# A change to a kernel

A Trainium2 kernel in Tile for eight cores. Each change is traced through the code before it is run; then its result is given, and at the end why.

## The inputs

From the reference program:

~~~python
kernel_name = 'mk_flamingo_gated_d2_seqx_r8_d5ba0e'
~~~

The reference program's inputs, by name, type and shape, before any split over the cores:

~~~text
x: bfloat16 [32, 64, 512]
ctx_4096: bfloat16 [32, 64, 512]
g_xattn: bfloat16 [2]
g_ffn: bfloat16 [2]
L0_xattn_Wq: bfloat16 [64, 64]
L0_xattn_bq: bfloat16 [64]
L0_xattn_Wk: bfloat16 [64, 64]
L0_xattn_bk: bfloat16 [64]
L0_xattn_Wv: bfloat16 [64, 64]
L0_xattn_bv: bfloat16 [64]
L0_xattn_Wo: bfloat16 [64, 64]
L0_xattn_bo: bfloat16 [64]
L0_ffn_route_w: bfloat16 [8, 512]
L0_ffn_A: bfloat16 [8, 16, 512]
L0_ffn_Bw: bfloat16 [8, 512, 16]
L1_xattn_Wq: bfloat16 [1536, 512]
L1_xattn_Wk: bfloat16 [384, 512]
L1_xattn_Wv: bfloat16 [384, 512]
L1_xattn_Wo: bfloat16 [512, 1536]
L1_ffn_router_w: bfloat16 [512, 16]
L1_ffn_router_b: bfloat16 [16]
L1_ffn_router_bias: bfloat16 [16]
L1_ffn_ew1: bfloat16 [16, 512, 128]
L1_ffn_eb1: bfloat16 [16, 128]
L1_ffn_ew2: bfloat16 [16, 512, 128]
L1_ffn_eb2: bfloat16 [16, 128]
L1_ffn_ew3: bfloat16 [16, 128, 512]
L1_ffn_eb3: bfloat16 [16, 512]
L1_ffn_sw1: bfloat16 [512, 256]
L1_ffn_sb1: bfloat16 [256]
L1_ffn_sw2: bfloat16 [512, 256]
L1_ffn_sb2: bfloat16 [256]
L1_ffn_sw3: bfloat16 [256, 512]
L1_ffn_sb3: bfloat16 [512]
~~~

## The kernel

This version passes the check below.

~~~python
import concourse.bass as bass
import concourse.tile as tile
from concourse import mybir
F = mybir.dt.float32
B = mybir.dt.bfloat16
A = mybir.AluOpType
ACT = mybir.ActivationFunctionType
X = mybir.AxisListType.X
BIG = -1.0e30
NS = 8
def input_shard_spec():
    r = ("core_a", "core_b", "hbm")
    return {"x": (r, None, None), "ctx_4096": (r, None, None)}
def windows(t, p0, p1, start, nblk, blk, width):
    v = t[p0:p1, start:start + width]
    ap = v.ap
    return bass.AP(v.tensor, v.offset, [ap[0], (blk, nblk), (1, width)])
def kernel(tc, ins, outs):
    nc = tc.nc
    V, S, G, T, SP = nc.vector, nc.scalar, nc.gpsimd, nc.tensor, nc.sync
    out = outs[0]
    from contextlib import ExitStack
    with ExitStack() as es:
        cp = es.enter_context(tc.sbuf_pool(name="const", bufs=1))
        wk = es.enter_context(tc.sbuf_pool(name="work", bufs=2))
        ps = es.enter_context(tc.psum_pool(name="ps", bufs=1))
        cur = [0]
        def bank():
            return ps.tile([128, 512], F, name="bank", tag=f"a{cur[0]}", bufs=4)
        def tbank():
            return ps.tile([128, 8, 128], B, name="tbank", tag=f"a{cur[0]}", bufs=4)
        share = {"qT": "kbd", "oT": "qbd", "pexp": "vm", "vT": "kpm", "pT": "kpm", "gb": "md", "x2": "xg", "rd": "ee0", "x3": "ee0", "x3T": "xT0", "vS": "ee1", "on": "ee2"}
        def wt(shape, dt, name, bufs=1):
            return wk.tile(shape, dt, name=name, tag=f"{share.get(name, name)}_{cur[0]}", bufs=bufs)
        with tc.block(schedule_with_timeline_sim=True):
            xb = cp.tile([128, 2, 512], B, name="xb")
            cb = cp.tile([128, 2, 512], B, name="cb")
            x_v = ins["x"].rearrange("(g b) c d -> (b c) g d", b=2)
            c_v = ins["ctx_4096"].rearrange("(g b) c d -> (b c) g d", b=2)
            w0 = cp.tile([64, 4, 64], B, name="w0")
            b0 = cp.tile([4, 64], B, name="b0")
            gts = cp.tile([128, 4], B, name="gts")
            SP.dma_start(out=xb[:], in_=x_v)
            S.dma_start(out=cb[:], in_=c_v)
            SP.dma_start(out=w0[:, 1, :], in_=ins["L0_xattn_Wk"][:, :])
            S.dma_start(out=w0[:, 0, :], in_=ins["L0_xattn_Wq"][:, :])
            SP.dma_start(out=b0[1:2, :], in_=ins["L0_xattn_bk"][:].unsqueeze(0))
            S.dma_start(out=b0[0:1, :], in_=ins["L0_xattn_bq"][:].unsqueeze(0))
            SP.dma_start(out=b0[2:3, :], in_=ins["L0_xattn_bv"][:].unsqueeze(0))
            S.preload_act_table_set("natural_log_exp_and_others")
            SP.dma_start(out=w0[:, 2, :], in_=ins["L0_xattn_Wv"][:, :])
            SP.dma_start(out=w0[:, 3, :], in_=ins["L0_xattn_Wo"][:, :])
            SP.dma_start(out=b0[3:4, :], in_=ins["L0_xattn_bo"][:].unsqueeze(0))
            SP.dma_start(out=gts[:, 0:2], in_=ins["g_xattn"][:].partition_broadcast(128))
            SP.dma_start(out=gts[:, 2:4], in_=ins["g_ffn"][:].partition_broadcast(128))
            rw0 = cp.tile([8, 512], B, name="rw0")
            SP.dma_start(out=rw0[:], in_=ins["L0_ffn_route_w"][:, :])
            bwn = cp.tile([128, 4, 8, 16], B, name="bwn")
            bwl = cp.tile([128, 8, 64], B, name="bwl")
            SP.dma_start(out=bwl[:], in_=ins["L0_ffn_Bw"].rearrange("e (p k) r -> p e (k r)", k=4))
            at = cp.tile([128, 4, 128], B, name="at")
            SP.dma_start_transpose(out=at[:], in_=ins["L0_ffn_A"].rearrange("e r d -> (e r) d"))
            ctxT = cp.tile([128, 4, 256], B, name="ctxT")
            SP.dma_start_transpose(out=ctxT[:], in_=ins["ctx_4096"].rearrange("b c d -> (b c) d"))
            rbias = cp.tile([128, 16], B, name="rbias")
            SP.dma_start(out=rbias[:], in_=ins["L1_ffn_router_bias"][:].partition_broadcast(128))
            rbc = cp.tile([16, 1], B, name="rbc")
            SP.dma_start(out=rbc[:], in_=ins["L1_ffn_router_bias"][:].unsqueeze(1))
            wkT = cp.tile([128, 4, 384], B, name="wkT")
            SP.dma_start_transpose(out=wkT[:], in_=ins["L1_xattn_Wk"][:, :])
            wvT = cp.tile([128, 4, 384], B, name="wvT")
            SP.dma_start_transpose(out=wvT[:], in_=ins["L1_xattn_Wv"][:, :])
            wqT = cp.tile([128, 4, 1536], B, name="wqT", tag="wqT")
            SP.dma_start_transpose(out=wqT[:], in_=ins["L1_xattn_Wq"][:, :])
            woT = cp.tile([128, 12, 512], B, name="woT", tag="woT")
            SP.dma_start_transpose(out=woT[:], in_=ins["L1_xattn_Wo"][:, :])
            rw1 = cp.tile([128, 4, 16], B, name="rw1")
            SP.dma_start(out=rw1[:], in_=ins["L1_ffn_router_w"].rearrange("(p k) e -> p k e", k=4))
            rb = cp.tile([128, 16], B, name="rb")
            SP.dma_start(out=rb[:], in_=ins["L1_ffn_router_b"][:].partition_broadcast(128))
            ebn = cp.tile([18, 2, 128], B, name="ebn")
            for i in (0, 1):
                SP.dma_start(out=ebn[0:16, i, :], in_=ins[f"L1_ffn_eb{i+1}"][:, :])
                SP.dma_start(out=ebn[16:18, i, :], in_=ins[f"L1_ffn_sb{i+1}"][:].rearrange("(a b) -> a b", b=128))
            eb3 = cp.tile([17, 512], B, name="eb3")
            SP.dma_start(out=eb3[0:16, :], in_=ins["L1_ffn_eb3"][:, :])
            SP.dma_start(out=eb3[16:17, :], in_=ins["L1_ffn_sb3"][:].unsqueeze(0))
            sw = [cp.tile([128, 4, 256], B, name=f"sw{i}") for i in (1, 2)]
            for i in (0, 1):
                SP.dma_start(out=sw[i][:], in_=ins[f"L1_ffn_sw{i+1}"].rearrange("(p k) i -> p k i", k=4))
            sw3 = cp.tile([128, 2, 512], B, name="sw3")
            SP.dma_start(out=sw3[:], in_=ins["L1_ffn_sw3"].rearrange("(c p) d -> p c d", p=128))
            ew12 = [cp.tile([128, NS, 4, 128], B, name=f"ew{i+1}") for i in (0, 1)]
            ew3 = cp.tile([128, NS, 512], B, name="ew3")
            def load_expert(e, t1, t2, t3):
                for i, t in ((0, t1), (1, t2)):
                    SP.dma_start(out=t, in_=ins[f"L1_ffn_ew{i+1}"][bass.ds(e, 1)].rearrange("e (p k) i -> p (e k) i", k=4))
                SP.dma_start(out=t3, in_=ins["L1_ffn_ew3"][bass.ds(e, 1)].rearrange("e i d -> i (e d)"))
            ident = cp.tile([128, 128], B, name="ident")
            G.memset(ident[:], 1.0)
            G.affine_select(out=ident[:], in_=ident[:], pattern=[[-1, 128]], compare_op=A.is_equal, fill=0.0, base=0, channel_multiplier=1)
            m32 = cp.tile([32, 47], B, name="m32")
            G.memset(m32[:], 0.0)
            G.affine_select(out=m32[:], in_=m32[:], pattern=[[1, 47]], compare_op=A.is_ge, fill=BIG, base=0, channel_multiplier=-1)
            G.affine_select(out=m32[:], in_=m32[:], pattern=[[-1, 47]], compare_op=A.is_ge, fill=BIG, base=15, channel_multiplier=1)
            zer = cp.tile([128, 128], B, name="zer")
            G.memset(zer[:], 0.0)
            hblk = cp.tile([128, 4, 32], B, name="hblk")
            dblk = cp.tile([128, 4, 8], B, name="dblk")
            G.memset(hblk[:], 0.0)
            G.memset(dblk[:], 0.0)
            mask = cp.tile([128, 47], B, name="mask")
            negi = cp.tile([128, 32], B, name="negi")
            for j in range(4):
                r = slice(32 * j, 32 * j + 32)
                G.memset(hblk[r, j, :], 1.0)
                G.memset(dblk[r, j, :], 1.0)
            hmask = cp.tile([128, 4], F, name="hmask")
            gmask = cp.tile([128, 4], F, name="gmask")
            epsT = cp.tile([128, 1], F, name="epsT")
            def consts():
                V.memset(epsT[:], 1e-5)
                V.tensor_reduce(out=hmask[:], in_=ident[:].rearrange("p (q h d) -> p h q d", q=4, d=8), op=A.add, axis=mybir.AxisListType.XY)
                V.tensor_reduce(out=gmask[:], in_=ident[:].rearrange("p (g r) -> p g r", g=4), op=A.add, axis=X)
                for j in range(4):
                    r = slice(32 * j, 32 * j + 32)
                    V.tensor_copy(out=mask[r, :], in_=m32[:])
                    V.tensor_scalar(out=negi[r, :], in0=ident[r, r], scalar1=-1.0, scalar2=None, op0=A.mult)
            tg = cp.tile([128, 4], F, name="tg")
            w0T = cp.tile([128, 4, 128], B, name="w0T")
            G.memset(w0T[:], 0.0)
            bia = cp.tile([128, 4], F, name="bia")
            bkm = cp.tile([128, 4], F, name="bkm")
            def w0_prep():
                pw, pw2 = bank(), bank()
                for i in (1, 0):
                    for h in range(2):
                        T.matmul(pw[64 * h:64 * h + 64, 64 * i:64 * i + 64], lhsT=w0[:, i, :], rhs=ident[0:64, 0:64], start=True, stop=True, tile_position=(0, 64 * h))
                for h in range(2):
                    r = slice(64 * h, 64 * h + 64)
                    V.tensor_copy(out=w0T[r, 0:2, r], in_=pw[r, 0:128].rearrange("p (a b) -> p a b", a=2))
                for h in range(2):
                    T.matmul(pw2[64 * h:64 * h + 64, 256:260], lhsT=b0[:], rhs=ident[0:4, 0:4], start=True, stop=True, tile_position=(0, 64 * h))
                for i in (2, 3):
                    for h in range(2):
                        T.matmul(pw2[64 * h:64 * h + 64, 64 * i:64 * i + 64], lhsT=w0[:, i, :], rhs=ident[0:64, 0:64], start=True, stop=True, tile_position=(0, 64 * h))
                V.tensor_copy(out=bia[:], in_=pw2[:, 256:260])
                V.tensor_scalar(out=bkm[:], in0=gmask[:], scalar1=bia[:, 1:2], scalar2=None, op0=A.mult)
                for h in range(2):
                    r = slice(64 * h, 64 * h + 64)
                    V.tensor_copy(out=w0T[r, 2:4, r], in_=pw2[r, 128:256].rearrange("p (a b) -> p a b", a=2))
            ebT = cp.tile([128, 2, 18], F, name="ebT")
            hid = cp.tile([128, 4, 4, 128], B, name="hid")
            kT = cp.tile([96, 4, 4, 128], B, name="kT")
            SC = 8.0 ** -0.5
            RS = 96.0 ** -0.5
            mrep = mask[:].unsqueeze(1)
            mine = [cp.tile([128, 512], B, name=f"mine{P}") for P in range(2)]
            tbo = cp.tile([128, 1], F, name="tbo")
            rT = cp.tile([128, 4, 8], B, name="rT")
            bwT = cp.tile([128, 4, 128], B, name="bwT")
            def gate_prep():
                eg = cp.tile([128, 4], F, name="eg")
                V.tensor_scalar(out=eg[:], in0=gts[:], scalar1=20.0, scalar2=-20.0, op0=A.min, op1=A.max)
                S.activation(out=eg[:], in_=eg[:], func=ACT.Exp, scale=2.0)
                V.tensor_scalar(out=eg[:], in0=eg[:], scalar1=1.0, scalar2=None, op0=A.add)
                V.reciprocal(out=eg[:], in_=eg[:])
                V.tensor_scalar(out=tg[:], in0=eg[:], scalar1=-2.0, scalar2=1.0, op0=A.mult, op1=A.add)
                V.tensor_tensor(out=tbo[:], in0=bia[:, 3:4], in1=tg[:, 0:1], op=A.mult)
            def ffn_prep():
                pr = tbank()
                V.tensor_copy(out=bwn[:], in_=bwl[:].rearrange("p e (k r) -> p k e r", k=4))
                for k in range(4):
                    T.transpose(pr[:, 4 + (k // 2), 64 * (k % 2):64 * (k % 2) + 8], rw0[:, 128 * k:128 * k + 128], ident[0:8, 0:8])
                    T.transpose(pr[:, k, :], bwn[:, k, :, :].rearrange("p e r -> p (e r)"), ident[:])
                V.tensor_copy(out=bwT[:].rearrange("p a b -> p (a b)").rearrange("p (o k) -> p k o", k=4), in_=pr[:, 0:4, :])
                for k in range(4):
                    V.tensor_copy(out=rT[:, k, :], in_=pr[:, 4 + (k // 2), 64 * (k % 2):64 * (k % 2) + 8])
            def layernorm(src):
                st = wt([128, 6], F, "st", 2)
                mv = wt([128, 2], F, "mv", 2)
                rs = wt([128, 1], F, "rs", 2)
                xn = wt([128, 512], B, "xn")
                V.bn_stats(out=st[:], in_=src)
                V.bn_aggr(out=mv[:], in_=st[:])
                S.activation(out=rs[:], in_=mv[:, 1:2], func=ACT.Ln, bias=epsT[:])
                S.activation(out=rs[:], in_=rs[:], func=ACT.Exp, scale=-0.5)
                V.tensor_scalar(out=xn[:], in0=src, scalar1=mv[:, 0:1], scalar2=rs[:], op0=A.subtract, op1=A.mult)
                return xn
            def layernorm_v(src):
                st = wt([128, 6], F, "st", 2)
                mv = wt([128, 2], F, "mv", 2)
                hv = wt([128, 1], F, "hv")
                y = wt([128, 2], F, "ny")
                xn = wt([128, 512], B, "xn")
                I = mybir.dt.int32
                V.bn_stats(out=st[:], in_=src)
                V.bn_aggr(out=mv[:], in_=st[:])
                V.tensor_scalar(out=hv[:], in0=mv[:, 1:2], scalar1=1e-5, scalar2=None, op0=A.add)
                V.tensor_scalar(out=y[:, 0:1].bitcast(I), in0=hv[:].bitcast(I), scalar1=1, scalar2=None, op0=A.logical_shift_right)
                V.tensor_scalar(out=y[:, 0:1].bitcast(I), in0=y[:, 0:1].bitcast(I), scalar1=-1, scalar2=0x5F3759DF, op0=A.mult, op1=A.add)
                V.tensor_scalar(out=hv[:], in0=hv[:], scalar1=-0.5, scalar2=None, op0=A.mult)
                for _ in range(4):
                    V.tensor_scalar(out=y[:, 1:2], in0=y[:, 0:1], scalar1=y[:, 0:1], scalar2=hv[:], op0=A.mult, op1=A.mult)
                    V.scalar_tensor_tensor(out=y[:, 0:1], in0=y[:, 1:2], scalar=1.5, in1=y[:, 0:1], op0=A.add, op1=A.mult)
                V.tensor_scalar(out=xn[:], in0=src, scalar1=mv[:, 0:1], scalar2=y[:, 0:1], op0=A.subtract, op1=A.mult)
                return xn
            def l0_attn(P):
                xn0 = xn0s[P]
                x1 = wt([128, 512], F, "x1")
                kp = wt([128, 576], B, "kp")
                vp = wt([128, 576], B, "vp")
                qp = wt([128, 560], B, "qp")
                md = wt([128, 4, 560], B, "md")
                kpm = wt([128, 4, 576], B, "kpm")
                qpm = wt([128, 4, 560], B, "qpm")
                for t in (kp, vp):
                    G.memset(t[:, 0:8], 0.0)
                    G.memset(t[:, 520:576], 0.0)
                G.memset(qp[:, 0:15], 0.0)
                G.memset(qp[:, 527:560], 0.0)
                G.memset(kpm[:, :, 0:8], 0.0)
                G.memset(kpm[:, :, 520:576], 0.0)
                G.memset(md[:, :, 0:15], 0.0)
                G.memset(md[:, :, 527:560], 0.0)
                pk, pv, pq = bank(), bank(), bank()
                T.matmul(pk[:], lhsT=w0T[:, 1, :], rhs=cb[:, P, :], start=True, stop=True)
                for g in range(4):
                    S.activation(out=kpm[:, g, 8:520], in_=pk[:], func=ACT.Identity, bias=bkm[:, g:g + 1], scale=gmask[:, g:g + 1])
                    if g == 1:
                        S.activation(out=kp[:, 8:520], in_=pk[:], func=ACT.Identity, bias=bia[:, 1:2])
                T.matmul(pq[:], lhsT=w0T[:, 0, :], rhs=xn0[:], start=True, stop=True)
                V.tensor_scalar(out=qp[:, 15:527], in0=pq[:], scalar1=bia[:, 0:1], scalar2=SC, op0=A.add, op1=A.mult)
                T.matmul(pv[:], lhsT=w0T[:, 2, :], rhs=cb[:, P, :], start=True, stop=True)
                kbd = wt([128, 18, 4, 32], B, "kbd")
                vm = wt([128, 18, 4, 32], B, "vm")
                qbd = wt([128, 16, 4, 32], B, "qbd")
                for h in range(4):
                    V.tensor_scalar(out=qbd[:, :, h, :], in0=qp[:, 15:527].rearrange("p (a b) -> p a b", b=32), scalar1=hmask[:, h:h + 1], scalar2=None, op0=A.mult)
                S.activation(out=vp[:, 8:520], in_=pv[:], func=ACT.Identity, bias=bia[:, 2:3])
                mx = wt([128, 4, 16], B, "mx")
                def s_stage(g):
                    for u in range(2):
                        sp = bank()
                        T.matmul(sp[:, 0:376], lhsT=ident[:], rhs=mrep.to_broadcast([128, 8, 47]), start=True, stop=False, skip_group_check=True)
                        for i in range(8):
                            ii = 8 * u + i
                            T.matmul(sp[:, 47 * i:47 * i + 47], lhsT=qbd[:, ii, :, :].rearrange("p a b -> p (a b)"),
                                     rhs=kpm[:, g, 32 * ii:32 * ii + 47], start=False, stop=(i == 7), skip_group_check=True)
                        us = slice(8 * u, 8 * u + 8)
                        V.tensor_reduce(out=mx[:, g, us], in_=sp[:, 0:376].rearrange("p (i s) -> p i s", s=47), op=A.max, axis=X)
                        G.tensor_tensor(out=md[:, g, 15 + 256 * u:271 + 256 * u].rearrange("p (a b) -> p a b", b=32), in0=mx[:, g, us].unsqueeze(2).to_broadcast([128, 8, 32]),
                                        in1=negi[:].unsqueeze(1).to_broadcast([128, 8, 32]), op=A.mult)
                def expand_k():
                    for h in range(4):
                        V.tensor_scalar(out=kbd[:, :, h, :], in0=kp[:].rearrange("p (a b) -> p a b", b=32), scalar1=hmask[:, h:h + 1], scalar2=None, op0=A.mult)
                def expand_q(g):
                    V.tensor_scalar(out=qpm[:, g, :], in0=qp[:], scalar1=gmask[:, g:g + 1], scalar2=None, op0=A.mult)
                def expand_v():
                    for h in range(4):
                        V.tensor_scalar(out=vm[:, :, h, :], in0=vp[:].rearrange("p (a b) -> p a b", b=32), scalar1=hmask[:, h:h + 1], scalar2=None, op0=A.mult)
                def t_stage(g):
                    ee = wt([128, 17, 47], B, f"ee{g}")
                    for j0, n in ((0, 8), (8, 9)):
                        st = bank()
                        T.matmul(st[:, 0:47 * n], lhsT=ident[:], rhs=mrep.to_broadcast([128, n, 47]), start=True, stop=False, skip_group_check=True)
                        for i in range(n):
                            j = j0 + i
                            T.matmul(st[:, 47 * i:47 * i + 47], lhsT=kbd[:, j, :, :].rearrange("p a b -> p (a b)"),
                                     rhs=qpm[:, g, 32 * j:32 * j + 47], start=False, stop=False, skip_group_check=True)
                        T.matmul(st[:, 0:47 * n], lhsT=hblk[:].rearrange("p a b -> p (a b)"), rhs=windows(md[:, g, :], 0, 128, 32 * j0, n, 32, 47), start=False, stop=True, skip_group_check=True)
                        S.activation(out=ee[:, j0:j0 + n, :].rearrange("p a b -> p (a b)"), in_=st[:, 0:47 * n], func=ACT.Exp)
                    return ee
                def v_stage(g, ee):
                    r = slice(32 * g, 32 * g + 32)
                    for j in range(17):
                        lo, hi = max(0, 32 * j - 15), min(512, 32 * j + 32)
                        o = 32 * j - 15
                        T.matmul(num[r, lo:hi], lhsT=vT[:, j, r], rhs=ee[:, j, lo - o:hi - o], start=False, stop=(j == 16), skip_group_check=True, tile_position=(0, 32 * g))
                    db = dblk[:].rearrange("p a b -> p (a b)")
                    T.matmul(den[r, :], lhsT=db, rhs=ee[:, 0:16, 15:47], start=True, stop=False, skip_group_check=True, tile_position=(0, 32 * g))
                    T.matmul(den[r, :].rearrange("p (a b) -> p a b", b=32)[:, :, 17:32], lhsT=db, rhs=ee[:, 1:17, 0:15], start=False, stop=True, skip_group_check=True, tile_position=(0, 32 * g))
                yield
                s_stage(0)
                yield
                expand_k()
                expand_q(0)
                s_stage(1)
                yield
                es_ = [t_stage(0)]
                yield
                expand_q(1)
                s_stage(2)
                yield
                es_.append(t_stage(1))
                yield
                expand_q(2)
                s_stage(3)
                yield
                es_.append(t_stage(2))
                yield
                expand_q(3)
                expand_v()
                vT = wt([128, 17, 128], B, "vT")
                for j0, n in ((0, 8), (8, 8), (16, 1)):
                    pt = tbank()
                    for j in range(n):
                        T.transpose(pt[:, j, :], vm[:, j0 + j, :, :].rearrange("p a b -> p (a b)"), ident[:])
                    S.copy(out=vT[:, j0:j0 + n, :], in_=pt[:, 0:n, :])
                yield
                es_.append(t_stage(3))
                xg = wt([128, 512], F, "xg")
                G.tensor_scalar(out=xg[:], in0=xb[:, P, :], scalar1=tbo[:], scalar2=None, op0=A.add)
                yield
                num, den = bank(), bank()
                T.matmul(num[:], lhsT=zer[:], rhs=cb[:, 0, :], start=True, stop=False, skip_group_check=True)
                for g in range(4):
                    v_stage(g, es_[g])
                    yield
                rd = wt([128, 512], F, "rd")
                S.activation(out=rd[:], in_=den[:], func=ACT.Ln)
                S.activation(out=rd[:], in_=rd[:], func=ACT.Exp, scale=-1.0)
                on = wt([128, 512], B, "on")
                V.tensor_tensor(out=on[:], in0=num[:], in1=rd[:], op=A.mult)
                po = bank()
                T.matmul(po[:], lhsT=w0T[:, 3, :], rhs=on[:], start=True, stop=True)
                V.scalar_tensor_tensor(out=x1[:], in0=po[:], scalar=tg[:, 0:1], in1=xg[:], op0=A.mult, op1=A.add)
                return x1
            def l0_ffn(P, x1):
                x2 = wt([128, 512], F, "x2")
                xn1 = layernorm(x1[:])
                pt = tbank()
                for k in range(4):
                    T.transpose(pt[:, k, :], xn1[:, 128 * k:128 * k + 128], ident[:])
                yield
                xT = wt([128, 4, 128], B, "xT0")
                V.tensor_copy(out=xT[:], in_=pt[:, 0:4, :])
                ph = bank()
                for k in range(4):
                    T.matmul(ph[:, 128:136], lhsT=xT[:, k, :], rhs=rT[:, k, :], start=(k == 0), stop=(k == 3))
                ph2 = bank()
                for k in range(4):
                    T.matmul(ph2[:, 0:128], lhsT=xT[:, k, :], rhs=at[:, k, :], start=(k == 0), stop=(k == 3))
                lg = wt([128, 8], F, "lg")
                V.tensor_copy(out=lg[:], in_=ph[:, 128:136])
                m1 = wt([128, 1], F, "m1")
                V.tensor_reduce(out=m1[:], in_=lg[:], op=A.max, axis=X)
                rw = wt([128, 8], F, "rw")
                V.scalar_tensor_tensor(out=rw[:], in0=lg[:], scalar=m1[:], in1=lg[:], op0=A.is_equal, op1=A.mult)
                wh = wt([128, 8, 16], B, "wh")
                V.tensor_tensor(out=wh[:], in0=ph2[:, 0:128].rearrange("p (e r) -> p e r", r=16), in1=rw[:].unsqueeze(2).to_broadcast([128, 8, 16]), op=A.mult)
                yield
                pt2 = tbank()
                T.transpose(pt2[:, 0, :], wh[:].rearrange("p a b -> p (a b)"), ident[:])
                whT = wt([128, 128], B, "whT")
                V.tensor_copy(out=whT[:], in_=pt2[:, 0, :])
                py = bank()
                T.matmul(py[:], lhsT=whT[:], rhs=bwT[:].rearrange("p a b -> p (a b)"), start=True, stop=True)
                V.scalar_tensor_tensor(out=x2[:], in0=py[:], scalar=tg[:, 2:3], in1=x1[:], op0=A.mult, op1=A.add)
                return x2
            def ctx_prep():
                V.tensor_copy(out=hid[:, :, :, 0:64], in_=ctxT[:].rearrange("p k (b s) -> p k b s", b=4))
                for v2 in range(2):
                    pk = bank()
                    for vv in range(2):
                        kv = 2 * v2 + vv
                        for k in range(4):
                            T.matmul(pk[0:96, 256 * vv:256 * vv + 256], lhsT=wkT[:, k, 96 * kv:96 * kv + 96], rhs=ctxT[:, k, :], start=(k == 0), stop=(k == 3))
                    S.copy(out=kT[:, 2 * v2:2 * v2 + 2, :, 0:64], in_=pk[0:96, :].rearrange("p (v b s) -> p v b s", v=2, b=4))
            def l1_attn(P, x2):
                x3 = wt([128, 512], F, "x3")
                xn2 = layernorm(x2[:])
                b0_ = 2 * P
                pt = tbank()
                for k in range(4):
                    T.transpose(pt[:, k, :], xn2[:, 128 * k:128 * k + 128], ident[:])
                V.tensor_copy(out=hid[:, :, b0_:b0_ + 2, 64:128], in_=pt[:, 0:4, :].rearrange("p k (b s) -> p k b s", b=2))
                yield
                lat = hid[:, :, b0_:b0_ + 2, 64:128]
                qT = wt([96, 2, 16, 64], B, "qT")
                vS = wt([128, 2, 384], B, "vS")
                pk = bank()
                for kv in range(4):
                    for k in range(4):
                        T.matmul(pk[0:96, 128 * kv:128 * kv + 128], lhsT=wkT[:, k, 96 * kv:96 * kv + 96], rhs=lat[:, k], start=(k == 0), stop=(k == 3))
                S.copy(out=kT[:, :, b0_:b0_ + 2, 64:128], in_=pk[0:96, :].rearrange("p (v b s) -> p v b s", v=4, b=2))
                for h4 in range(4):
                    pq = bank()
                    for hh in range(4):
                        h = 4 * h4 + hh
                        for k in range(4):
                            T.matmul(pq[0:96, 128 * hh:128 * hh + 128], lhsT=wqT[:, k, 96 * h:96 * h + 96], rhs=lat[:, k], start=(k == 0), stop=(k == 3))
                    (S.copy if h4 % 2 else V.tensor_copy)(out=qT[:, :, 4 * h4:4 * h4 + 4, :].rearrange("p b h q -> p h b q"), in_=pq[0:96, :].rearrange("p (h b q) -> p h b q", h=4, b=2))
                    yield
                for b in range(2):
                    pv = bank()
                    for k in range(4):
                        T.matmul(pv[:, 0:384], lhsT=hid[:, k, b0_ + b, :], rhs=wvT[:, k, :], start=(k == 0), stop=(k == 3))
                    (S.copy if b % 2 else V.tensor_copy)(out=vS[:, b, :], in_=pv[:, 0:384])
                oT = wt([128, 12, 128], B, "oT")
                pexps = wt([128, 2, 8, 128], B, "pexp")
                pTs = wt([128, 2, 8, 128], B, "pT")
                for b in range(2):
                    pexp, pT = pexps[:, b], pTs[:, b]
                    sm = wt([128, 8], F, "sm", 2)
                    nm = wt([128, 8], F, "nm", 2)
                    ri = wt([128, 8], F, "ri", 2)
                    yield
                    for u in range(2):
                        sc = bank()
                        for i in range(4):
                            ii = 4 * u + i
                            kv, hf = ii // 2, ii % 2
                            T.matmul(sc[:, 128 * i:128 * i + 128], lhsT=qT[:, b, 4 * kv + 2 * hf:4 * kv + 2 * hf + 2, :].rearrange("p h q -> p (h q)"),
                                     rhs=kT[:, kv, b0_ + b, :], start=True, stop=True)
                        us = slice(4 * u, 4 * u + 4)
                        V.tensor_reduce(out=nm[:, us], in_=sc[:].rearrange("p (i s) -> p i s", s=128), op=A.max, axis=X)
                        V.tensor_scalar(out=nm[:, us], in0=nm[:, us], scalar1=-RS, scalar2=None, op0=A.mult)
                        for i in range(4):
                            S.activation(out=pexp[:, 4 * u + i, :], in_=sc[:, 128 * i:128 * i + 128], func=ACT.Exp, scale=RS, bias=nm[:, 4 * u + i:4 * u + i + 1], accum_out=sm[:, 4 * u + i:4 * u + i + 1])
                        V.reciprocal(out=ri[:, us], in_=sm[:, us])
                        V.tensor_tensor(out=pexp[:, us, :], in0=pexp[:, us, :], in1=ri[:, us].unsqueeze(2).to_broadcast([128, 4, 128]), op=A.mult)
                    yield
                    pt = tbank()
                    for i in range(8):
                        T.transpose(pt[:, i, :], pexp[:, i, :], ident[:])
                    V.tensor_copy(out=pT, in_=pt[:])
                    segs = ((0, 0, 96, 0), (0, 96, 32, 1), (1, 0, 64, 1), (1, 64, 64, 2), (2, 0, 32, 2), (2, 32, 32, 3), (2, 64, 64, 3))
                    yield
                    for k2 in range(2):
                        po = bank()
                        for kv in (2 * k2, 2 * k2 + 1):
                            pr4 = pT[:, 2 * kv:2 * kv + 2, :].rearrange("p a (g q) -> p (a g) q", g=2)
                            used = [0, 0, 0, 0]
                            for c, p0, n, g in segs:
                                col = 96 * kv + used[g]
                                used[g] += n
                                cc = 3 * (kv - 2 * k2) + c
                                T.matmul(po[p0:p0 + n, 64 * cc:64 * cc + 64], lhsT=vS[:, b, col:col + n], rhs=pr4[:, g, :], start=True, stop=True, tile_position=(0, p0), skip_group_check=True)
                        (S.copy if k2 else V.tensor_copy)(out=oT[:, 6 * k2:6 * k2 + 6, 64 * b:64 * b + 64], in_=po[:, 0:384].rearrange("p (c q) -> p c q", q=64))
                yield
                py = bank()
                for c in range(12):
                    T.matmul(py[:], lhsT=oT[:, c, :], rhs=woT[:, c, :], start=(c == 0), stop=(c == 11))
                V.scalar_tensor_tensor(out=x3[:], in0=py[:], scalar=tg[:, 1:2], in1=x2[:], op0=A.mult, op1=A.add)
                return x3
            perm = cp.tile([18, 18], B, name="perm")
            idx = cp.tile([1, 17], mybir.dt.int32, name="idx")
            def rank_prep():
                tri = cp.tile([16, 16], F, name="tri")
                io = cp.tile([16, 16], F, name="io")
                ic = cp.tile([16, 1], B, name="ic")
                G.memset(tri[:], 1.0)
                G.affine_select(out=tri[:], in_=tri[:], pattern=[[-1, 16]], compare_op=A.is_gt, fill=0.0, base=0, channel_multiplier=1)
                G.iota(io[:], pattern=[[1, 16]], base=0, channel_multiplier=0, allow_small_or_imprecise_dtypes=True)
                G.iota(ic[:], pattern=[[0, 1]], base=0, channel_multiplier=1, allow_small_or_imprecise_dtypes=True)
                rbf = cp.tile([16, 1], F, name="rbf")
                c1 = cp.tile([16, 16], F, name="c1")
                c2 = cp.tile([16, 16], F, name="c2")
                rk = cp.tile([16, 1], F, name="rk")
                V.tensor_copy(out=rbf[:], in_=rbc[:])
                V.tensor_scalar(out=c1[:], in0=rbias[0:16, :], scalar1=rbf[:], scalar2=None, op0=A.is_gt)
                V.scalar_tensor_tensor(out=c2[:], in0=rbias[0:16, :], scalar=rbf[:], in1=tri[:], op0=A.is_equal, op1=A.mult)
                V.tensor_tensor(out=c1[:], in0=c1[:], in1=c2[:], op=A.add)
                V.tensor_reduce(out=rk[:], in_=c1[:], op=A.add, axis=X)
                V.tensor_copy(out=perm[:], in_=ident[0:18, 0:18])
                V.tensor_scalar(out=perm[0:16, 0:16], in0=io[:], scalar1=rk[:], scalar2=None, op0=A.is_equal)
                bf = cp.tile([1, 16], F, name="bf")
                m8 = cp.tile([1, 8], F, name="m8b")
                V.tensor_copy(out=bf[:], in_=rbias[0:1, :])
                V.max(out=m8[:], in_=bf[:])
                V.tensor_scalar(out=m8[:, 1:2], in0=m8[:, 1:2], scalar1=-1.01, scalar2=None, op0=A.add)
                V.tensor_scalar(out=bf[:], in0=bf[:], scalar1=m8[:, 1:2], scalar2=None, op0=A.is_ge)
                cn = cp.tile([1, 1], F, name="cn")
                V.tensor_reduce(out=cn[:], in_=bf[:], op=A.add, axis=X)
                V.tensor_copy(out=idx[:, 16:17], in_=cn[:])
                pi = bank()
                T.matmul(pi[0:1, 0:16], lhsT=ic[:], rhs=perm[0:16, 0:16], start=True, stop=True)
                V.tensor_copy(out=idx[:, 0:16], in_=pi[0:1, 0:16])
                for s in range(NS):
                    e = nc.values_load(idx[0:1, s:s + 1], engines={mybir.EngineType.SP}, min_val=0, max_val=15)
                    load_expert(e, ew12[0][:, s], ew12[1][:, s], ew3[:, s, :])
            def moe_prep():
                pb = bank()
                for i in (0, 1):
                    T.matmul(pb[:, 18 * i:18 * i + 18], lhsT=ebn[:, i, :], rhs=perm[:], start=True, stop=True)
                V.tensor_copy(out=ebT[:], in_=pb[:, 0:36].rearrange("p (a b) -> p a b", a=2))
            def gate_rows(out, lo, n, gT):
                for r in range(n):
                    T.matmul(out[:, 128 * r:128 * r + 128], lhsT=perm[0:16, lo + r:lo + r + 1].to_broadcast([16, 128]), rhs=gT[0:16, :], start=True, stop=True)
            def expert(ph, s1, hh, w1, w2, ei, x3T):
                for a, w in ((0, w1), (1, w2)):
                    for k in range(4):
                        T.matmul(ph[:, 128 * a:128 * a + 128], lhsT=w(k), rhs=x3T[:, k, :], start=(k == 0), stop=(k == 3))
                S.activation(out=s1, in_=ph[:, 0:128], func=ACT.Silu, bias=ebT[:, 0, ei:ei + 1])
                V.scalar_tensor_tensor(out=hh, in0=ph[:, 128:256], scalar=ebT[:, 1, ei:ei + 1], in1=s1, op0=A.add, op1=A.mult)
            engs = (mybir.EngineType.PE, mybir.EngineType.DVE, mybir.EngineType.Activation)
            many = []
            def more_experts(P, x3, x3T, gT):
                if not many:
                    many.append(nc.values_load(idx[0:1, 16:17], engines=set(engs) | {mybir.EngineType.SP}, min_val=0, max_val=16))
                with tc.If(many[0] > NS):
                    acc2 = bank()
                    for s in range(NS, 16):
                        t1 = wt([128, 4, 128], B, "f1")
                        t2 = wt([128, 4, 128], B, "f2")
                        t3 = wt([128, 512], B, "f3")
                        e = nc.values_load(idx[0:1, s:s + 1], engines={mybir.EngineType.SP}, min_val=0, max_val=15)
                        load_expert(e, t1[:], t2[:], t3[:])
                        ph, pg = bank(), bank()
                        gate_rows(pg, s, 1, gT)
                        f4 = wt([128, 128], B, "f4")
                        f5 = wt([128, 128], B, "f5")
                        expert(ph, f4[:], f5[:], lambda k: t1[:, k, :], lambda k: t2[:, k, :], s, x3T)
                        V.tensor_tensor(out=f5[:], in0=f5[:], in1=pg[:, 0:128], op=A.mult)
                        T.matmul(acc2[:], lhsT=f5[:], rhs=t3[:], start=(s == NS), stop=(s == 15))
                    V.scalar_tensor_tensor(out=x3[:], in0=acc2[:], scalar=tg[:, 3:4], in1=x3[:], op0=A.mult, op1=A.add)
            def moe(P, x3):
                xn3 = layernorm_v(x3[:])
                x3T = wt([128, 4, 128], B, "x3T")
                pt = tbank()
                for k in range(4):
                    T.transpose(pt[:, k, :], xn3[:].rearrange("p (d k) -> p k d", k=4)[:, k, :], ident[:])
                V.tensor_copy(out=x3T[:], in_=pt[:, 0:4, :])
                yield
                gT = wt([17, 128], B, "gT")
                V.memset(gT[:], 1.0)
                pl = bank()
                for k in range(4):
                    T.matmul(pl[:, 0:16], lhsT=x3T[:, k, :], rhs=rw1[:, k, :], start=(k == 0), stop=(k == 3))
                lg = wt([128, 16], F, "lg1")
                V.tensor_tensor(out=lg[:], in0=pl[:, 0:16], in1=rb[:], op=A.add)
                nm = wt([128, 1], F, "nm1")
                V.tensor_reduce(out=nm[:], in_=lg[:], op=A.max, axis=X)
                V.tensor_scalar(out=nm[:], in0=nm[:], scalar1=-0.5, scalar2=None, op0=A.mult)
                ssum = wt([128, 1], F, "ssum")
                pr1 = wt([128, 16], F, "pr1")
                S.activation(out=lg[:], in_=lg[:], func=ACT.Tanh, scale=0.5, bias=nm[:])
                V.tensor_scalar(out=pr1[:], in0=lg[:], scalar1=-1.0, scalar2=1.0, op0=A.mult, op1=A.add)
                V.reciprocal(out=pr1[:], in_=pr1[:])
                V.scalar_tensor_tensor(out=pr1[:], in0=lg[:], scalar=1.0, in1=pr1[:], op0=A.add, op1=A.mult)
                V.tensor_reduce(out=ssum[:], in_=pr1[:], op=A.add, axis=X)
                V.reciprocal(out=ssum[:], in_=ssum[:])
                scr = wt([128, 16], F, "scr")
                V.scalar_tensor_tensor(out=scr[:], in0=pr1[:], scalar=ssum[:], in1=rbias[:], op0=A.mult, op1=A.add)
                m8 = wt([128, 8], F, "m8")
                V.max(out=m8[:], in_=scr[:])
                gt = wt([128, 16], B, "gt")
                V.scalar_tensor_tensor(out=gt[:], in0=scr[:], scalar=m8[:, 1:2], in1=scr[:], op0=A.is_ge, op1=A.mult)
                yield
                pg = tbank()
                T.transpose(pg[0:16, 0, :], gt[:], ident[:])
                V.tensor_copy(out=gT[0:16, :], in_=pg[0:16, 0, :])
                gb = wt([128, NS, 128], B, "gb")
                for q in range(NS // 4):
                    pgb = bank()
                    gate_rows(pgb, 4 * q, 4, gT)
                    (S.copy if q % 2 else V.tensor_copy)(out=gb[:, 4 * q:4 * q + 4, :], in_=pgb[:].rearrange("p (a b) -> p a b", a=4))
                yield
                more_experts(P, x3, x3T, gT)
                acc = bank()
                T.matmul(acc[:], lhsT=gT[:], rhs=eb3[:], start=True, stop=False)
                for e2 in range(1 + NS // 2):
                    ph = bank()
                    hh = wt([128, 2, 128], B, "hh", 2)
                    s1 = wt([128, 2, 128], B, "s1", 2)
                    for z in range(2):
                        s = 2 * e2 + z - 2
                        if s < 0:
                            w = [lambda k, a=a: sw[a][:, k, 128 * z:128 * z + 128] for a in range(2)]
                        else:
                            w = [lambda k, a=a: ew12[a][:, s, k, :] for a in range(2)]
                        expert(ph[:, 256 * z:256 * z + 256], s1[:, z, :], hh[:, z, :], w[0], w[1], s if s >= 0 else 18 + s, x3T)
                    if e2 > 0:
                        V.tensor_tensor(out=hh[:], in0=hh[:], in1=gb[:, 2 * e2 - 2:2 * e2, :], op=A.mult)
                    yield
                    for z in range(2):
                        s = 2 * e2 + z - 2
                        w3 = sw3[:, s + 2, :] if s < 0 else ew3[:, s, :]
                        T.matmul(acc[:], lhsT=hh[:, z, :], rhs=w3, start=False, stop=(s == NS - 1))
                V.scalar_tensor_tensor(out=mine[P][:], in0=acc[:], scalar=tg[:, 3:4], in1=x3[:], op0=A.mult, op1=A.add)
            def late():
                stack = ExitStack()
                seen = set()
                for i in reversed(nc.cur_bb.bb.instructions):
                    if i.engine in engs and i.engine not in seen:
                        seen.add(i.engine)
                        stack.enter_context(tc.issue_after(i))
                return stack
            def stream(P):
                x1 = yield from l0_attn(P)
                yield
                x2 = yield from l0_ffn(P, x1)
                yield
                x3 = yield from l1_attn(P, x2)
                yield
                yield from moe(P, x3)
            with tc.manual_schedule(engines={mybir.EngineType.DVE}):
                consts()
                xn0s = []
                for P in range(2):
                    cur[0] = P
                    xn0s.append(layernorm(xb[:, P, :]))
                cur[0] = 0
                w0_prep()
            gens = [stream(0), stream(1)]
            step = [0, 0]
            alive = [True, True]
            events = {4: gate_prep, 9: ffn_prep, 11: rank_prep, 17: ctx_prep, 24: moe_prep}
            LAG = 7
            def advance(P):
                if not alive[P]:
                    return
                cur[0] = P
                try:
                    next(gens[P])
                except StopIteration:
                    alive[P] = False
                step[P] += 1
                f = events.get(step[P]) if P == 0 else None
                if f:
                    with late():
                        f()
            while any(alive):
                advance(0)
                if step[0] > LAG or not alive[0]:
                    advance(1)
        every = [cp.tile([128, 8, 512], B, name=f"every{P}", tag=("wqT", "woT")[P]) for P in range(2)]
        ov = out.rearrange("(r h b) c d -> h (b c) r d", h=2, b=2)
        with tc.collective(replica_groups=[list(range(8))], shared_outs=[e[:] for e in every], sems=2) as cc:
            for P in range(2):
                cc.remote_dma_broadcast_einops(every[P][:], mine[P][:], remote_sem=cc.sems[P], repeat="R p f -> S p R f")
            for P in range(2):
                cc.wait_inc(cc.sems[P], 16, acquire=[every[P][:]])
        for P in range(2):
            (SP if P == 0 else S).dma_start(out=ov[P], in_=every[P][:])
~~~

## The check

Each version is built for the chip and then run in the instruction-level simulator with its race detector on. The run must end, and the outputs must be finite and agree with the reference within bounds. A version can fail by a data race, a semaphore race, a deadlock, NaN or inf, wrong values, a read of memory that it has not written, or a refusal by the build. The simulator fills memory that was never written with NaN and refuses most reads of bytes that still belong to an earlier tile. Tile gives a tile its slot at its first write; tiles of one tag take their slots in the order in which the code first writes them, while other ready work may be reordered; a deadlock over slots is found when the kernel is built.

## Change 1, to the kernel above

~~~diff
--- before.py
+++ after.py
@@ -176,6 +176,10 @@
                 V.tensor_copy(out=bwT[:].rearrange("p a b -> p (a b)").rearrange("p (o k) -> p k o", k=4), in_=pr[:, 0:4, :])
                 for k in range(4):
                     V.tensor_copy(out=rT[:, k, :], in_=pr[:, 4 + (k // 2), 64 * (k % 2):64 * (k % 2) + 8])
+            def warm(rhs, n):
+                b = bank()
+                for _ in range(n):
+                    T.matmul(b[:, 0:rhs.free_size()], lhsT=ident[:], rhs=rhs, start=True, stop=True)
             def layernorm(src):
                 st = wt([128, 6], F, "st", 2)
                 mv = wt([128, 2], F, "mv", 2)
@@ -200,8 +204,9 @@
                 V.tensor_scalar(out=y[:, 0:1].bitcast(I), in0=hv[:].bitcast(I), scalar1=1, scalar2=None, op0=A.logical_shift_right)
                 V.tensor_scalar(out=y[:, 0:1].bitcast(I), in0=y[:, 0:1].bitcast(I), scalar1=-1, scalar2=0x5F3759DF, op0=A.mult, op1=A.add)
                 V.tensor_scalar(out=hv[:], in0=hv[:], scalar1=-0.5, scalar2=None, op0=A.mult)
-                for _ in range(4):
-                    V.tensor_scalar(out=y[:, 1:2], in0=y[:, 0:1], scalar1=y[:, 0:1], scalar2=hv[:], op0=A.mult, op1=A.mult)
+                for _ in range(3):
+                    V.tensor_tensor(out=y[:, 1:2], in0=y[:, 0:1], in1=y[:, 0:1], op=A.mult)
+                    V.tensor_tensor(out=y[:, 1:2], in0=y[:, 1:2], in1=hv[:], op=A.mult)
                     V.scalar_tensor_tensor(out=y[:, 0:1], in0=y[:, 1:2], scalar=1.5, in1=y[:, 0:1], op0=A.add, op1=A.mult)
                 V.tensor_scalar(out=xn[:], in0=src, scalar1=mv[:, 0:1], scalar2=y[:, 0:1], op0=A.subtract, op1=A.mult)
                 return xn
@@ -500,14 +505,13 @@
                 if not many:
                     many.append(nc.values_load(idx[0:1, 16:17], engines=set(engs) | {mybir.EngineType.SP}, min_val=0, max_val=16))
                 with tc.If(many[0] > NS):
-                    acc2 = bank()
+                    acc2, ph, pg = bank(), bank(), bank()
                     for s in range(NS, 16):
                         t1 = wt([128, 4, 128], B, "f1")
                         t2 = wt([128, 4, 128], B, "f2")
                         t3 = wt([128, 512], B, "f3")
                         e = nc.values_load(idx[0:1, s:s + 1], engines={mybir.EngineType.SP}, min_val=0, max_val=15)
                         load_expert(e, t1[:], t2[:], t3[:])
-                        ph, pg = bank(), bank()
                         gate_rows(pg, s, 1, gT)
                         f4 = wt([128, 128], B, "f4")
                         f5 = wt([128, 128], B, "f5")
@@ -516,7 +520,7 @@
                         T.matmul(acc2[:], lhsT=f5[:], rhs=t3[:], start=(s == NS), stop=(s == 15))
                     V.scalar_tensor_tensor(out=x3[:], in0=acc2[:], scalar=tg[:, 3:4], in1=x3[:], op0=A.mult, op1=A.add)
             def moe(P, x3):
-                xn3 = layernorm_v(x3[:])
+                xn3 = (layernorm_v if P else layernorm)(x3[:])
                 x3T = wt([128, 4, 128], B, "x3T")
                 pt = tbank()
                 for k in range(4):
@@ -532,13 +536,17 @@
                 V.tensor_tensor(out=lg[:], in0=pl[:, 0:16], in1=rb[:], op=A.add)
                 nm = wt([128, 1], F, "nm1")
                 V.tensor_reduce(out=nm[:], in_=lg[:], op=A.max, axis=X)
-                V.tensor_scalar(out=nm[:], in0=nm[:], scalar1=-0.5, scalar2=None, op0=A.mult)
                 ssum = wt([128, 1], F, "ssum")
                 pr1 = wt([128, 16], F, "pr1")
-                S.activation(out=lg[:], in_=lg[:], func=ACT.Tanh, scale=0.5, bias=nm[:])
-                V.tensor_scalar(out=pr1[:], in0=lg[:], scalar1=-1.0, scalar2=1.0, op0=A.mult, op1=A.add)
-                V.reciprocal(out=pr1[:], in_=pr1[:])
-                V.scalar_tensor_tensor(out=pr1[:], in0=lg[:], scalar=1.0, in1=pr1[:], op0=A.add, op1=A.mult)
+                if P == 0:
+                    V.tensor_scalar(out=nm[:], in0=nm[:], scalar1=-1.0, scalar2=None, op0=A.mult)
+                    S.activation(out=pr1[:], in_=lg[:], func=ACT.Exp, bias=nm[:])
+                else:
+                    V.tensor_scalar(out=nm[:], in0=nm[:], scalar1=-0.5, scalar2=None, op0=A.mult)
+                    S.activation(out=lg[:], in_=lg[:], func=ACT.Tanh, scale=0.5, bias=nm[:])
+                    V.tensor_scalar(out=pr1[:], in0=lg[:], scalar1=-1.0, scalar2=1.0, op0=A.mult, op1=A.add)
+                    V.reciprocal(out=pr1[:], in_=pr1[:])
+                    V.scalar_tensor_tensor(out=pr1[:], in0=lg[:], scalar=1.0, in1=pr1[:], op0=A.add, op1=A.mult)
                 V.tensor_reduce(out=ssum[:], in_=pr1[:], op=A.add, axis=X)
                 V.reciprocal(out=ssum[:], in_=ssum[:])
                 scr = wt([128, 16], F, "scr")
@@ -557,13 +565,11 @@
                     gate_rows(pgb, 4 * q, 4, gT)
                     (S.copy if q % 2 else V.tensor_copy)(out=gb[:, 4 * q:4 * q + 4, :], in_=pgb[:].rearrange("p (a b) -> p a b", a=4))
                 yield
-                more_experts(P, x3, x3T, gT)
                 acc = bank()
-                T.matmul(acc[:], lhsT=gT[:], rhs=eb3[:], start=True, stop=False)
                 for e2 in range(1 + NS // 2):
                     ph = bank()
-                    hh = wt([128, 2, 128], B, "hh", 2)
-                    s1 = wt([128, 2, 128], B, "s1", 2)
+                    hh = wt([128, 2, 128], B, "hh", 3)
+                    s1 = wt([128, 2, 128], B, "s1", 3)
                     for z in range(2):
                         s = 2 * e2 + z - 2
                         if s < 0:
@@ -577,7 +583,9 @@
                     for z in range(2):
                         s = 2 * e2 + z - 2
                         w3 = sw3[:, s + 2, :] if s < 0 else ew3[:, s, :]
-                        T.matmul(acc[:], lhsT=hh[:, z, :], rhs=w3, start=False, stop=(s == NS - 1))
+                        T.matmul(acc[:], lhsT=hh[:, z, :], rhs=w3, start=(s == -2), stop=False)
+                T.matmul(acc[:], lhsT=gT[:], rhs=eb3[:], start=False, stop=True)
+                more_experts(P, x3, x3T, gT)
                 V.scalar_tensor_tensor(out=mine[P][:], in0=acc[:], scalar=tg[:, 3:4], in1=x3[:], op0=A.mult, op1=A.add)
             def late():
                 stack = ExitStack()
~~~

### Trace

1. Hunks in order.
 - `warm(rhs, n)` is defined. It would take one `bank()` and issue n matmuls.
 - `layernorm_v`: the loop goes from 4 trips to 3, and one two-op `tensor_scalar` becomes two `tensor_tensor` on `y` and `hv`.
 - `more_experts`: `acc2, ph, pg` are all taken before the `s` loop, tag `a{P}`, 4 banks.
 - `moe`: stream 0 uses `layernorm`, stream 1 `layernorm_v`.
 - Softmax: stream 0 uses Exp into `pr1`, stream 1 keeps Tanh.
 - `hh`, `s1`: bufs 2 to 3. The bias matmul and the `more_experts` call leave the front of the expert loop.
 - The w3 matmuls use `start=(s == -2), stop=False`. The bias matmul follows with `stop=True`, then `more_experts`, then the final `mine[P]` write.

2. `warm`: is it called? No printed line calls it, so neither its bank nor `rhs.free_size()` is evaluated. It has no effect.

3. Newton step. `y[:, 1:2] = y0*y0`, then `y[:, 1:2] *= hv`, with `hv = -0.5*(var+1e-5)`, then `y0 = (y1 + 1.5)*y0`. This is the inverse square root step, as before. All operands are [128,1] fp32 in SBUF starting at partition 0, so both inputs of each `tensor_tensor` share a quadrant; the hang in the Trainium skill's VectorE page needs inputs in different quadrants. Are three trips enough? The seed error is about 3.4e-2; a trip squares it times 1.5: 1.8e-3, 4.7e-6, then fp32 rounding. The bf16 `xn` cannot show the missing fourth trip.

4. Stream 0's norm. `layernorm(x3[:])` writes `st`, `mv`, `rs` (bufs 2) and `xn` (bufs 1), tags `_0`. The earlier `xn` is xn2, whose last readers are the four transposes at the start of `l1_attn`, long before. `epsT` is written by `V.memset(epsT[:], 1e-5)` in `consts()`, traced first. The result is exp(-0.5*ln(var+eps)), the same quantity. The returned tile is [128,512] bf16 in both branches, as the `(d k)` rearrange needs.

5. Softmax of stream 0. `nm = max`, then `nm = -nm`, then `pr1 = exp(lg + nm)`. The Tanh route has t = tanh((l-m)/2) and (1+t)/(1-t) = exp(l-m), so both give the same numerator. `pr1` is written in full [128,16] by ScalarE before `tensor_reduce` reads it. The sum is at least 1, so the reciprocal is finite. `lg` is not read after that in stream 0. Could the activation table be wrong? Exp and Silu alternate between the streams; the Trainium skill's ScalarE page says a back-end pass places a load before every activation that needs one. That costs time, not values.

6. Near ties in the top two: `scr >= m8[:, 1:2]` now sees slightly different rounding in stream 0. Both formulas approximate the same value, and an altered selection needs two scores within that rounding. This is a small open risk, not a finding.

7. Space. `hh` and `s1` are 2*128*2 = 512 bytes each; one more buffer of each in two streams adds 2048 bytes per partition. Rough totals: const about 88.6 KB, work about 51.8 KB per stream, about 192 KB in all, against about 212,800 usable bytes. Roughly 20 KB stays free.

8. Accumulation in `acc`. e2=0: z=0 gives s=-2, start=True; z=1 gives s=-1, start=False. e2=1: s=0,1, False. e2=4: s=6,7, stop=False. Then `gT` [17,128] against `eb3` [17,512], start=False, stop=True. The first matmul covers all 128 partitions and 512 columns, so every column's bits are fresh and all later ones add. Does another start fall in that bank in between? The `ph` matmuls between trips start groups in their own tiles, and two live PSUM tiles never share a bank. The other stream uses the other tag. The group holds; the sum has the same eleven terms, reordered.

9. Are `gT` and `eb3` still valid at the end? `gT` has bufs 1 and one allocation per stream, its row 16 still 1.0 from `V.memset(gT[:], 1.0)` because the copy fills only rows 0:16. `eb3` is a constant with its own tag. Both stand.

10. First write order for tag `a0`: `acc = bank()` comes first in text, but its first write is now after the `yield` of e2=0, so the order is ph(e2=0), acc, ph(e2=1), up to ph(e2=4). ph(e2=0) is filled and read by Silu and the `scalar_tensor_tensor` without needing `acc`. At e2=1, `acc` holds one bank and three remain for `ph`; each frees after its own readers. No cycle.

11. Banks at the `If`. Before it, `acc` is complete but still unread, so it holds one of 4. Inside, first writes are `pg` (gate_rows), `ph`, then `acc2`: 1 + 3 = 4, exactly full. Could an older `ph` still hold a slot through something after the `If`? ph(e2=4) is last read by `expert`'s `in0=ph[:, 128:256]`, traced before the block. `pgb` and `pl` are read earlier still. Nothing inside takes a further bank, since `ph, pg = bank(), bank()` left the loop. Stream 1's live banks are in `a1`, which stream 0's block never requests. The count closes.

12. Reuse of `ph`, `pg` over trips. s=8: `pg` columns 0:128 written, `ph` columns 0:256 written in two finished groups, VectorE reads `pg[:, 0:128]`. s=9: `gate_rows` rewrites `pg` after that read, an ordinary tracked write after read; the same for `ph` after Silu and the DVE read. s=15 is alike. `acc2` starts at s=8 and stops at s=15, in its own bank.

13. Moved `If` and step counts. Stream 0 yields 31 times before `moe`, then 32, 33, 34 and 35 to 39 for the five e2 trips; the `If` falls in advance 40. The yields did not move, so events 4, 9, 11, 17 and 24 fire at the same places, and `late()` runs before any `If`. `many` is loaded at stream 0's block, reused by stream 1's later one, and `idx` was written at event 11. The body uses PE, DVE, ACT and SP, all in the load's engine set.

14. `x3` across the `If`: the body ends with `x3 = acc2*tg + x3`, and the final line reads `in1=x3[:]` after it. Either branch leaves a written `x3`. Its tag `ee0_0` has no later tile. `x3T` and `gT` are also still live in the block. `gb` is read only before it.

15. Weighing. No certain fault appears. The riskiest new access is `acc` held across the `If` with three more banks taken; `acc2, ph, pg = bank(), bank(), bank()` outside the loop closes it at exactly four. What remains is a routing near-tie in stream 0 and the builder's handling of a PSUM tile live across a conditional block. The forecast is a pass.

Verdict before the run: it passes the check (chance of passing: 87 in 100).

### Result

The version passed the check.

## Why change 1 passed

A near version deadlocked:

~~~text
concourse.bass_interp.DeadlockException: Deadlock detected!
Tile bank_2054 (needed by I-2035, BassTileConditionalBlock from kernel.py::507) is waiting for a slot of tag 'a0' of pool 'ps' (bufs=4); only 1 of that tag's slots is held (by bank_1781), but this control-flow block can't start until as many are free as its body uses.
If the tiles on a line above must be live at the same time, raise bufs= for their tag or give some of them another tag.
Core 0, ins I-2302, InstTensorScalarPtr from kernel.py::590 deadlocked waiting for instruction I-2301, InstTensorScalarPtr from kernel.py::522 to complete in instruction I-2302
[cut]
~~~

From that version to this one:

~~~diff
--- before.py
+++ after.py
@@ -506,5 +506,5 @@
                     many.append(nc.values_load(idx[0:1, 16:17], engines=set(engs) | {mybir.EngineType.SP}, min_val=0, max_val=16))
                 with tc.If(many[0] > NS):
-                    acc2 = bank()
+                    acc2, ph, pg = bank(), bank(), bank()
                     for s in range(NS, 16):
                         t1 = wt([128, 4, 128], B, "f1")
@@ -513,5 +513,4 @@
                         e = nc.values_load(idx[0:1, s:s + 1], engines={mybir.EngineType.SP}, min_val=0, max_val=15)
                         load_expert(e, t1[:], t2[:], t3[:])
-                        ph, pg = bank(), bank()
                         gate_rows(pg, s, 1, gT)
                         f4 = wt([128, 128], B, "f4")
~~~

The tightest place is stream 0's conditional block. The change moves `more_experts(P, x3, x3T, gT)` behind the expert loop. By then `acc` is complete but unread: its only reader, the `mine[P]` write, is traced after the block. So `acc` keeps one of the four slots of tag `a0`.

The rule comes from the message: a control-flow block "can't start until as many are free as its body uses". The line `acc2, ph, pg = bank(), bank(), bank()` before the `s` loop makes the body use three tiles, and 1 + 3 = 4.

In the near version `ph, pg = bank(), bank()` stood inside the loop of eight trips. With `acc2` that is 17 tiles over four slots. Its message says one slot is held, by `bank_1781`; the code makes that `acc`, the only bank of tag `a0` still unread there. Three slots were free and the block still waited, so its body needed all four. That slot is freed only after the block, and the block waits for it. I-2302, likely the `mine[P]` write, waits for I-2301, likely the `x3` update that ends the block.

The kernel before the change also took `ph, pg` in the loop. It was protected because `more_experts` ran before `acc = bank()`, with nothing of the tag held across the block.

The sum in `acc` stays right: `start=(s == -2)` opens it, and `gT` with `stop=True` closes it.

The trace in hindsight. The forecast was right. Step 11 decided it: `acc` plus three tiles fills the four banks, and it named the hoisted allocation as what keeps the count. It assumed rather than stated that all the body's slots must be free at the block's start; the near version's message supplies that rule.
Recounted: 31 yields before `moe` and the block in advance 40, eleven terms in `acc`, 2048 bytes of growth, about 20 KB free.
The result settles step 15's doubt about a tile live across the block, and, for the inputs run, step 6's near-tie doubt. Other inputs are not run. Step 5's table-load claim rests on a skill page for the chip; the simulator pass does not settle it there.

To carry over. When a conditional block moves to where a PSUM tile that its body does not use is live across it, add the slots held from outside by such tiles to all the slots that the block's body uses, and compare with `bufs`. Allocations inside a loop in the body can raise that use to every slot of the tag.
